# A change to a kernel

A Trainium2 kernel in raw Bass. Each change is traced through the code before it is run; then its result is given, and at the end why.

## The inputs

From the reference program:

~~~python
kernel_name = 'mk_xattn_ffn_d1_seqx_r2_861f9f'
~~~

The reference program's inputs, by name, type and shape:

~~~text
x: float32 [2, 2048, 512]
ctx_1024: float32 [2, 77, 512]
L0_xattn_Wq: float32 [512, 512]
L0_xattn_bq: float32 [512]
L0_xattn_Wk: float32 [512, 512]
L0_xattn_bk: float32 [512]
L0_xattn_Wv: float32 [512, 512]
L0_xattn_bv: float32 [512]
L0_xattn_Wo: float32 [512, 512]
L0_xattn_bo: float32 [512]
L0_ffn_w_gate: float32 [1408, 512]
L0_ffn_w_up: float32 [1408, 512]
L0_ffn_w_down: float32 [512, 1408]
~~~

## The kernel

This version passes the check below. Parts that the changes do not touch are left out, as marked.

~~~python
from collections import namedtuple
from contextlib import ExitStack
import numpy as np
import concourse.bass as bass
from concourse import mybir
F32 = mybir.dt.float32
F32R = mybir.dt.float32r
BF16 = mybir.dt.bfloat16
I16 = mybir.dt.int16
ACT = mybir.ActivationFunctionType
ALU = mybir.AluOpType
AX = mybir.AxisListType
P = 128
B, SEQ, E = 2, 2048, 512
CTX = 77
HEADS, HD = 16, 32
FF = 1408
EC = E // P
FC = FF // P
T = B * SEQ // P
# ... lines 21 to 29 left out
HALF_ROWS = HALF_HEADS * CTX
PV_CHUNKS = -(-HALF_ROWS // P)
VW = HD + 1
def pv_chunk(k):
    lo, hi = k * P, min((k + 1) * P, HALF_ROWS)
    return hi - lo, lo // CTX, (hi - 1) // CTX
PLACED = sum(pv_chunk(k)[2] - pv_chunk(k)[1] + 1 for k in range(PV_CHUNKS))
PV_HEADS = max(pv_chunk(k)[2] - pv_chunk(k)[1] + 1 for k in range(PV_CHUNKS))
BLK = 16
QMAX = 6.0
TINY = 1e-12
TIES_DOWN = 1.0 - 2.0 ** -23
EXP_MASK = 0x7F80
HALF_BIT = 0x0040
# ... lines 44 to 51 stand in the diff
def valid(t):
    return not isinstance(t, int) or 0 <= t < T
def reached(value):
    return not isinstance(value, int) or value > 0
def bcast(ap, n):
    return ap.unsqueeze(2).to_broadcast([ap.shape[0], ap.shape[1], n])
def blocks(ap):
    return ap.rearrange("p (b k) -> p b k", k=BLK)
class Part:
    def __init__(self, lo=None, hi=None):
        self.cols = slice(lo, hi)
        self.blocks = slice(lo and lo // BLK, hi and hi // BLK)
ALL = Part()
class Quant:
    def __init__(self, ctx, nc, name, n):
        nb = n // BLK
        sb = lambda s, shape, dt=F32: ctx.enter_context(nc.sbuf_tensor(f"{name}_{s}", shape, dt))
        sem = lambda s: ctx.enter_context(nc.semaphore(f"{name}_{s}"))
# ... lines 70 to 74 left out
        self.z_ready, self.shifted_ready = sem("z_ready"), sem("shifted_ready")
        self.magic_ready, self.sum_ready, self.grid_ready = sem("magic_ready"), sem("sum_ready"), sem("grid_ready")
    def block_max(self, v, src, part=ALL):
        v.tensor_reduce(self.amax[:, part.blocks], blocks(src[:, part.cols]), AX.X, ALU.max,
                        apply_absolute_value=True).then_inc(self.amax_ready, 1)
    def block_scale(self, v, done, factor=1.0 / QMAX, part=ALL):
        v.wait_ge(self.amax_ready, done)
        v.tensor_scalar(self.scale[:, part.blocks], self.amax[:, part.blocks], factor, TINY,
                        ALU.mult, ALU.max).then_inc(self.scale_ready, 1)
    def invert(self, v, done, part=ALL):
        v.wait_ge(self.scale_ready, done)
        v.reciprocal(self.inv[:, part.blocks], self.scale[:, part.blocks]).then_inc(self.inv_ready, 1)
    def negate(self, v, done, factor=1.0, part=ALL):
        v.wait_ge(self.inv_ready, done)
        v.tensor_scalar(self.ninv[:, part.blocks], self.inv[:, part.blocks], factor, -TIES_DOWN,
                        ALU.mult, ALU.mult).then_inc(self.ninv_ready, 1)
    def divide(self, v, done, src, part=ALL):
        v.wait_ge(self.ninv_ready, done)
        v.tensor_tensor(blocks(self.z[:, part.cols]), blocks(src[:, part.cols]), bcast(self.ninv[:, part.blocks], BLK),
                        ALU.mult).then_inc(self.z_ready, 1)
    def shift(self, s, done, part=ALL):
        s.wait_ge(self.z_ready, done)
        s.activation(self.magic[:, part.cols], self.z[:, part.cols], ACT.Copy, scale=ULP_SHIFT).then_inc(self.shifted_ready, 1)
    def make_magic(self, v, done, part=ALL):
        v.wait_ge(self.shifted_ready, done)
        magic = self.magic[:, part.cols].bitcast(I16)
        v.tensor_scalar(magic, magic, EXP_MASK, HALF_BIT, ALU.bitwise_and, ALU.bitwise_or).then_inc(self.magic_ready, 1)
    def add_magic(self, v, done, part=ALL):
        v.wait_ge(self.magic_ready, done)
        v.scalar_tensor_tensor(out=self.z[:, part.cols], in0=self.magic[:, part.cols], scalar=ULP_FLOOR,
                               in1=self.z[:, part.cols], op0=ALU.max, op1=ALU.add).then_inc(self.sum_ready, 1)
    def take_magic(self, v, done, part=ALL):
        v.wait_ge(self.sum_ready, done)
        v.scalar_tensor_tensor(out=self.z[:, part.cols], in0=self.magic[:, part.cols], scalar=ULP_FLOOR,
                               in1=self.z[:, part.cols], op0=ALU.max, op1=ALU.subtract).then_inc(self.grid_ready, 1)
    def rescale(self, v, done, out, part=ALL):
        v.wait_ge(self.grid_ready, done)
        return v.tensor_tensor(blocks(out[:, part.cols]), blocks(self.z[:, part.cols]),
                               bcast(self.scale[:, part.blocks], BLK), ALU.mult)
def split_matmuls(pe, out, pairs, rhs_slice=None):
    n = len(pairs)
    last = None
    for i, (lh, ll, rh, rl) in enumerate(pairs):
        pe.matmul(out, lh, rh, start=(i == 0), stop=False)
        pe.matmul(out, lh, rl, start=False, stop=False)
        last = pe.matmul(out, ll, rh, start=False, stop=(i == n - 1))
    return last
ROW = 2 * FF
KEPT = 3 * P
ROOM = ROW - KEPT
class Setup:
    def __init__(self, nc):
        with ExitStack() as sctx:
            def row(*tiles):
                sctx.enter_context(nc.sbuf_tensor(f"kept_{tiles[0][0]}", [P, KEPT], F32))
                made = [sctx.enter_context(nc.sbuf_tensor(name, shape, F32)) for name, shape in tiles]
                used = sum(int(np.prod(shape[1:])) for _, shape in tiles)
                sctx.enter_context(nc.sbuf_tensor(f"left_{tiles[0][0]}", [P, ROOM - used], F32))
# ... lines 133 to 137 left out
class Shared:
    def __init__(self, ctx, nc):
        sb = lambda name, shape, dt=F32: ctx.enter_context(nc.sbuf_tensor(name, shape, dt))
        self.setup = Setup(nc)
        self.wguh, self.wgul = sb("wguh", [P, EC, 2 * FF], F32R), sb("wgul", [P, EC, 2 * FF], F32R)
        self.ident = sb("ident", [P, P])
# ... lines 144 to 150 left out
        self.xn_ps = ctx.enter_context(nc.psum_tensor("xn_ps", [P, 512], F32))
        self.x1_stored, self.wd_stored = ctx.enter_context(nc.semaphore("x1_stored")), ctx.enter_context(nc.semaphore("wd_stored"))
GU_PIECES = 2 * FC
PIECES = GU_PIECES + FC
BY_DMA = 3
class FfnInput:
    def __init__(self, ctx, nc, k):
        sb = lambda name, shape: ctx.enter_context(nc.sbuf_tensor(name, shape, F32))
        sem = lambda name: ctx.enter_context(nc.semaphore(name))
# ... lines 160 to 167 left out
        self.xqT_done, self.xqh_ready, self.xql_ready = sem("xqT_done"), sem("xqh_ready"), sem("xql_ready")
# ... lines 169 to 174 left out
    def norm_stats(self, dve, t):
        dve.wait_ge(self.x1_loaded, 16 * (t + 1))
        dve.bn_stats(self.stats[:], self.x1(t)).then_inc(self.stats_ready, 1)
        dve.wait_ge(self.stats_ready, 1)
        dve.wait_ge(self.stats_ready, t + 1)
        dve.bn_aggr(self.mv[:], self.stats[:]).then_inc(self.mv_ready, 1)
    def scalars(self, pool, t):
        pool.wait_ge(self.mv_ready, t + 1)
        pool.tensor_tensor(self.nmean[:], self.mv[:, 0:1], self.k.minus_one[:], ALU.mult).then_inc(self.nmean_ready, 1)
# ... lines 184 to 189 left out
        pool.tensor_tensor(self.rstd_q[:], self.rstd[:], self.k.over_qmax[:], ALU.mult).then_inc(self.rstd_q_ready, 1)
    def centre(self, act, t):
        act.wait_ge(self.nmean_ready, t + 1)
        act.wait_ge(self.x1_loaded, 16 * (t + 1))
        if reached(t):
            act.wait_ge(self.quant.z_ready, PIECES + t)
        act.activation(self.k.xn[:], self.x1(t), ACT.Identity, bias=self.nmean[:, 0:1], scale=1.0).then_inc(self.xc_ready, 1)
    def block_max(self, dve, t):
        dve.wait_ge(self.xc_ready, t + 1)
        self.quant.block_max(dve, self.k.xn[:])
# ... lines 200 to 206 left out
    def grid(self, dve, t):
        dve.wait_ge(self.quant.sum_ready, PIECES + t + 1)
        dve.scalar_tensor_tensor(out=self.quant.magic[:], in0=self.quant.magic[:], scalar=ULP_FLOOR, in1=self.quant.z[:],
                                 op0=ALU.max, op1=ALU.subtract).then_inc(self.quant.grid_ready, 1)
# ... lines 211 to 216 left out
    def transpose(self, pe, t):
        pe.wait_ge(self.xq_ready, t + 1)
        if reached(t):
            pe.wait_ge(self.xql_ready, t)
        for c in range(EC):
            last = pe.transpose(self.k.xn_ps[:, c * P:(c + 1) * P], self.turned(t)[:, c * P:(c + 1) * P], self.k.ident[:])
        last.then_inc(self.xqT_done, 1)
    def high(self, act, t):
        act.wait_ge(self.xqT_done, t + 1)
        act.activation(self.k.xnh[:].rearrange("p c k -> p (c k)"), self.k.xn_ps[:], ACT.Copy).then_inc(self.xqh_ready, 1)
    def low(self, dve, t):
        dve.wait_ge(self.xqh_ready, t + 1)
        dve.tensor_tensor(self.k.xnl[:].rearrange("p c k -> p (c k)"), self.k.xn_ps[:],
                          self.k.xnh[:].rearrange("p c k -> p (c k)").bitcast(F32), ALU.subtract).then_inc(self.xql_ready, 1)
Parts = namedtuple("Parts", "sp pool pe act dve")
Over = namedtuple("Over", "q_done q_taken probsT_taken att_ready wo_done x1_ready xb_ready")
def attention(nc, keep, k, f, x, ctx_in, Wq, bq, Wk, bk, Wv, bv, Wo, bo, w_gate, w_up, w_down, x1_dram, wd_dram, ws_dram):
    with ExitStack() as ctx:
        sb = lambda name, shape, dt=F32: ctx.enter_context(nc.sbuf_tensor(name, shape, dt))
        ps = lambda name, shape: ctx.enter_context(nc.psum_tensor(name, shape, F32))
        sem = lambda name: keep.enter_context(nc.semaphore(name))
        TP = 3
        ident = k.ident
# ... lines 240 to 248 left out
        xin, xn, xnh, xnl, w_q, wquant, xn_ps = k.xin, k.xn, k.xnh, k.xnl, k.w_q, k.quant, k.xn_ps
        w_in = sb("w_in", [P, 2, E])
        grid_t = sb("grid_t", [P, 2, EC, P], BF16)
        w_rows, w_wide = sb("w_rows", [E // BLK, P]), sb("w_wide", [P, EC * P])
# ... lines 253 to 278 left out
        q_ps = ps("q_ps", [P, 512])
        s_ps = ps("s_ps", [P, S_BANKS, 512])
        o_ps = ps("o_ps", [P, 2, 512])
        w_ps = ps("w_ps", [P, 512])
# ... lines 283 to 297 left out
        pv_done, rsum_ready, att_ready = sem("pv_done"), sem("rsum_ready"), sem("att_ready")
# ... lines 299 to 306 left out
        def run(eng, iteration, a):
            for lo, hi in LOOPS + [(LAST + 1, LAST + 1)]:
                for one in range(a, lo):
                    iteration(one, one + 2)
                if lo < hi:
                    with eng.Fori(lo, hi) as i:
                        iteration(i, i + 2, down=(lo >= GU_PIECES))
                a = hi
        def piece(n):
            return not isinstance(n, int) or 0 <= n < PIECES
# ... lines 317 to 320 left out
        def sp_part(sp):
# ... lines 322 to 330 left out
            def load_piece(n):
                if n >= 2:
                    sp.wait_ge(wquant.z_ready, n - 1)
# ... lines 334 to 355 left out
            def scales_in(n):
# ... lines 357 to 359 left out
                sp.dma_start(w_wide[:], ws_dram.rearrange("b c k -> b (c k)").unsqueeze(1).to_broadcast(
                    [P // BLK, BLK, EC * P])).then_inc(w_wide_loaded, 16)
# ... lines 362 to 379 left out
            sp.dma_start(bv_all[:], bv.rearrange("(a n) -> a n", a=1).to_broadcast(bv_all.shape)).then_inc(bv_loaded, 16)
            sp.dma_start(bo_all[:], bo.rearrange("(a n) -> a n", a=1).to_broadcast(bo_all.shape)).then_inc(rows_loaded, 16)
# ... lines 382 to 389 left out
            for b in range(B):
                sp.wait_ge(v_ready, b + 1)
                for c in range(PV_CHUNKS):
                    rows, h0, h1 = pv_chunk(c)
                    for h in range(h0, h1 + 1):
                        lo, hi = max(h * CTX, c * P), min((h + 1) * CTX, c * P + rows)
                        sp.dma_start(vbd[lo - c * P:hi - c * P, b, :, c, (h - h0) * VW:(h - h0 + 1) * VW],
                                     vext[lo - h * CTX:hi - h * CTX, b, :, h, :]).then_inc(v_placed[b], 16)
# ... lines 398 to 414 left out
        def pool_part(pool):
# ... lines 416 to 431 left out
            def scale_turned(n):
# ... lines 433 to 437 left out
                pool.tensor_tensor(w_q[:].rearrange("p (c k) -> p c k", k=P), grid_t[:, n % 2],
                                   w_wide[:].rearrange("p (c k) -> p c k", k=P), ALU.mult).then_inc(wq_ready, 1)
# ... lines 440 to 449 left out
            pool.memset(ident[:], 0.0).then_inc(ident_zero, 1)
# ... lines 451 to 481 left out
        def pe_part(pe, first_gate, first_up):
# ... lines 483 to 543 left out
            def transpose_scales(n):
                pe.wait_ge(wquant.scale_ready, n + 1)
                pe.wait_ge(xnl_ready, min(n, T) if isinstance(n, int) else n)
                pe.transpose(xn_ps[0:E // BLK, 0:P], wquant.scale[:], ident[:]).then_inc(w_rows_done, 1)
            def transpose_att(t):
                pe.wait_ge(att_ready, 2 * (t + 1))
# ... lines 550 to 601 left out
            def probs_v(t):
                pe.wait_ge(pT_ready, S_BANKS * (t + 1))
                if reached(t):
                    pe.wait_ge(att_ready, 2 * t)
# ... lines 606 to 668 left out
        def act_part(act):
            def att_high(t):
# ... lines 671 to 673 left out
                act.activation(ath[:].rearrange("p c k -> p (c k)"), w_ps[:], ACT.Copy).then_inc(ath_ready, 1)
            def q_copy(t):
# ... lines 676 to 678 left out
                act.activation(q[:], q_ps[:], ACT.Copy).then_inc(q_copied, 1)
            def piece_high(n, down):
# ... lines 681 to 694 left out
                act.activation(dst, src[:].rearrange("p (c k) -> p c k", k=P), ACT.Copy).then_inc(wh_ready, 1)
            def scale_rows(n):
# ... lines 697 to 699 left out
                act.activation(w_rows[:], xn_ps[0:E // BLK, 0:P], ACT.Copy).then_inc(w_rows_ready, 1)
            def probs_copy(t):
                if reached(t):
                    act.wait_ge(pv_done, 2 * t)
                for bank in range(S_BANKS):
                    n0, n1 = 4 * bank, min(4 * bank + 4, 2 * PV_CHUNKS)
                    act.wait_ge(pT_done, S_BANKS * t + bank + 1)
                    act.activation(probsT[:, n0:n1, :].rearrange("p c k -> p (c k)"), s_ps[:, bank, 0:(n1 - n0) * P],
                                   ACT.Copy).then_inc(pT_ready, 1)
            def xn_high(t):
# ... lines 710 to 712 left out
                act.activation(xnh[:].rearrange("p c k -> p (c k)"), xn_ps[:], ACT.Copy).then_inc(xnh_ready, 1)
# ... lines 714 to 723 left out
            def iteration(a, n, down=None):
                down = n - 1 >= GU_PIECES if isinstance(n, int) else down
                if first_input(a, 0):
                    act.wait_ge(xnT_done, T)
                    f.centre(act, 0)
                if first_input(a, 1):
                    f.centre(act, 1)
                if first_input(a, 2):
                    f.centre(act, 2)
                if valid(a):
                    q_copy(a)
                if valid(a - 2):
                    att_high(a - 2)
                if valid(a - 1):
                    probs_copy(a - 1)
                if piece(n):
                    if not isinstance(n, int) or n > BY_DMA:
# ... lines 741 to 746 left out
                if valid(a + 1):
                    xn_high(a + 1)
                if valid(a):
# ... lines 750 to 752 left out
                if by_dma(n):
                    scale_rows(n)
# ... lines 755 to 757 left out
            def weight_high(i):
                for n in range(i * EC, (i + 1) * EC):
                    act.wait_ge(wt_done, n + 1)
                    act.activation((wkt, wqh, wvt, woh)[i][:, n % EC, :], tp[:, n % TP, :], ACT.Copy).then_inc(wth_ready, 1)
# ... lines 762 to 776 left out
        def dve_part(dve):
# ... lines 778 to 788 left out
            def xn_low(t):
                dve.wait_ge(xnh_ready, t + 1)
                dve.tensor_tensor(xnl[:].rearrange("p c k -> p (c k)"), xn_ps[:],
# ... lines 792 to 807 left out
            def normalise_att(t):
                if reached(t):
                    dve.wait_ge(atT_done, t)
                for half in range(2):
                    heads = slice(half * HALF_HEADS, (half + 1) * HALF_HEADS)
                    o = o_ps[:, half, 0:HALF_HEADS * VW].rearrange("p (h w) -> p h w", w=VW)
                    dve.wait_ge(pv_done, 2 * t + half + 1)
                    dve.reciprocal(rsum[:, heads].unsqueeze(2), o[:, :, HD:VW]).then_inc(rsum_ready, 1)
                    dve.wait_ge(rsum_ready, 2 * t + half + 1)
                    dve.tensor_tensor(att[:, half * 256:(half + 1) * 256].rearrange("p (h d) -> p h d", d=HD),
                                      o[:, :, 0:HD], bcast(rsum[:, heads], HD), ALU.mult).then_inc(att_ready, 1)
            def norm_stats(t):
                dve.wait_ge(x_loaded, 16 * (t + 1))
                dve.bn_stats(stats[:], xin[:, t % RING, :]).then_inc(stats_ready, 1)
                dve.wait_ge(stats_ready, 1)
                dve.wait_ge(stats_ready, t + 1)
                dve.bn_aggr(mv[:], stats[:]).then_inc(mv_ready, 1)
            def norm_apply(t):
# ... lines 826 to 828 left out
                dve.tensor_scalar(xn[:], xin[:, t % RING, :], mv[:, 0:1], rstd[:, 0:1],
                                  ALU.subtract, ALU.mult).then_inc(xn_ready, 1)
            def piece_low(n, down):
# ... lines 832 to 837 left out
                src = w_q if by_dma(n) else xn_ps
# ... lines 839 to 844 left out
            def iteration(a, n, down=None):
                down = n - 2 >= GU_PIECES if isinstance(n, int) else down
                w = w_in[:, n % 2, :]
                u = a - T + 1
                if piece(n):
                    dve.wait_ge(piece_loaded, 16 * (n + 1))
                    wquant.block_max(dve, w)
                if first_input(a, 0, 1, 2):
                    f.block_max(dve, u)
                if valid(a - 2):
# ... lines 855 to 862 left out
                if piece(n):
                    if not isinstance(n, int) or n > BY_DMA:
# ... lines 865 to 868 left out
                if valid(a):
# ... lines 870 to 878 left out
                if first_input(a, 2):
                    f.grid(dve, u)
                if valid(a + 1):
# ... lines 882 to 886 left out
                if valid(a - 2):
# ... lines 888 to 890 left out
                if valid(a):
                    score_max(a)
                if valid(a + 2):
                    norm_stats(a + 2)
                elif a - T + 2 in (0, 1, 2):
                    f.norm_stats(dve, a - T + 2)
                if valid(a - 1):
                    normalise_att(a - 1)
                if valid(a + 2):
# ... lines 900 to 902 left out
            def biases():
# ... lines 904 to 907 left out
                dve.tensor_scalar(bkc[:], s_ps[:, 2, 8:8 + EC], SCALE, None, ALU.mult).then_inc(small_ready, 1)
            def keys():
# ... lines 910 to 912 left out
                for b in range(B):
                    for i in range(4):
                        r = slice(i * HD, (i + 1) * HD)
                        last = dve.scalar_tensor_tensor(
                            out=kbd[r, b, :, i * CTX:(i + 1) * CTX],
                            in0=kp[r].rearrange("p a (c s) -> p (a c) s", c=2)[:, :, b * CTX:(b + 1) * CTX],
                            scalar=SCALE, in1=bcast(bkc[r, :], CTX), op0=ALU.mult, op1=ALU.add)
# ... lines 920 to 927 left out
            def weight_low(i):
                hi, lo = ((wqh, wql), (woh, wol))[i // 2]
                for n in range(i * EC, (i + 1) * EC):
                    dve.wait_ge(wth_ready, n + 1)
                    dve.tensor_tensor(lo[:, n % EC, :], tp[:, n % TP, :], hi[:, n % EC, :].bitcast(F32),
                                      ALU.subtract).then_inc(wtl_ready, 1)
            def piece_scales(n):
                dve.wait_ge(piece_loaded, 16 * (n + 1))
                wquant.block_max(dve, w_in[:, n % 2, :])
# ... lines 937 to 946 left out
            dve.tensor_copy(ident16[:], ident[:])
            norm_stats(0)
# ... lines 949 to 952 left out
            norm_stats(1)
# ... lines 954 to 964 left out
            norm_stats(2)
# ... lines 966 to 972 left out
            run(dve, iteration, 1)
        over = Over(q_done, q_ready, pT_ready, att_ready, wo_done, x1_ready, xb_ready)
        return Parts(sp_part, pool_part, pe_part, act_part, dve_part), over
def feed_forward(nc, keep, k, f, over, x1_dram, wd_dram, st_dram, out):
    with ExitStack() as ctx:
# ... lines 978 to 984 stand in the diff
        hqh, hql = sb("hqh", [P, FC, P], F32R), sb("hql", [P, FC, P], F32R)
        y = sb("y", [P, 2, E])
        hquant = Quant(ctx, nc, "hquant", FF)
        hg = sb("hg", [P, FF], BF16)
        hgt = sb("hgt", [P, FC, P], BF16)
        xgt = sb("xgt", [P, EC, P], BF16)
        xf = k.w_q[:].rearrange("p (c k) -> p c k", k=P)
        scale_cols = sb("scale_cols", [P, SB])
# ... lines 993 to 1001 stand in the diff
        gate_done, up_done, silu_ready, hid_ready = (sem(n) for n in ("gate_done", "up_done", "silu_ready", "hid_ready"))
        cols_ready, rows_done, rows_ready = sem("cols_ready"), sem("rows_done"), sem("rows_ready")
        rows_stored, wide_loaded, hgt_loaded = sem("rows_stored"), sem("wide_loaded"), sem("hgt_loaded")
        xgt_loaded, xf_ready = sem("xgt_loaded"), sem("xf_ready")
        x_wide_loaded, first_cols_ready = sem("x_wide_loaded"), sem("first_cols_ready")
        hqf_ready, hqh_ready, hql_ready = sem("hqf_ready"), sem("hqh_ready"), sem("hql_ready")
        last_ready, lastT_done, lasth_ready, lastl_ready = (sem(n) for n in (
            "last_ready", "lastT_done", "lasth_ready", "lastl_ready"))
        down_done, y_ready, y_stored = sem("down_done"), sem("y_ready"), sem("y_stored")
        x1_t = x1_dram.rearrange("(t p) d -> t p d", p=P)
        out_t = out.rearrange("b (t p) d -> (b t) p d", p=P)
# ... lines 1013 to 1019 stand in the diff
            return not isinstance(t, int) or 2 <= t < T
        def rounded(a):
            if not isinstance(a, int):
                return a + 2
            return {0: 3, 1: None}.get(a, a + 2 if a + 2 < T else None)
        def halves_of(t):
            if isinstance(t, int) and t == 1:
                return hqh[:, 0:EC, :], hql[:, 0:EC, :]
            return xqh, xql
        def is_end(t):
            return isinstance(t, int) and t == END
        def is_pen(t):
            return isinstance(t, int) and t == END - 1
        LOOP_FROM, LOOP_TO = 4, T - 2
        WD_PARTS = [(0, 6), (6, 9), (9, FC)]
        MID = HQ_GROUPS[1][1]
        penh, penl = (w[:, 1, 0:FF].rearrange("p (c k) -> p c k", k=P) for w in (k.wguh, k.wgul))
        def high_of(t):
            return lasth if is_end(t) else penh if is_pen(t) else hqh[:]
        def low_of(t):
            return lastl if is_end(t) else penl if is_pen(t) else hql[:]
        def sum_of(t):
            return u_ps[:, 1, :] if is_end(t) else u_ps[:, 0, :] if is_pen(t) else d_ps[:]
# ... lines 1043 to 1047 left out
            for a in range(LOOP_TO, T):
                iteration(a)
        def attention_over(eng):
            eng.wait_ge(over.wo_done, T)
            eng.wait_ge(over.x1_ready, T)
# ... lines 1053 to 1058 stand in the diff
                pe.wait_ge(f.xql_ready, 1)
# ... lines 1060 to 1072 stand in the diff
            def store(t):
                sp.wait_ge(y_ready, t + 1)
                if reached(t):
                    sp.wait_ge(y_stored, 16 * t)
                sp.dma_start(out_t[t], y[:, t % 2, :]).then_inc(y_stored, 16)
# ... lines 1078 to 1085 stand in the diff
                if reached(t):
                    sp.wait_ge(hqf_ready, t)
                sp.dma_start_transpose(hgt[:], hg[:]).then_inc(hgt_loaded, 16)
            def x_scales_in(t):
# ... lines 1090 to 1104 stand in the diff
            def x_transposed(t):
                sp.wait_ge(xquant.grid_ready, PIECES + t + 1)
                if reached(t - 2):
                    sp.wait_ge(xf_ready, t - 2)
                sp.dma_start_transpose(xgt[:], xquant.magic[:]).then_inc(xgt_loaded, 16)
            attention_over(sp)
            for a in range(T + 3):
                if valid(a - 3):
                    store(a - 3)
                    if a - 3 + RING < T:
# ... lines 1115 to 1121 stand in the diff
                    grid_transposed(a - 1)
                if a == 1:
                    load_down(1)
                if direct(a + 2):
                    x_transposed(a + 2)
# ... lines 1127 to 1129 left out
        def pool_part(pool):
            def iteration(a):
                if rounded(a) is not None:
                    f.scalars(pool, rounded(a))
            run(pool, iteration)
        def pe_part(pe):
            def gate(t, c):
                if c == 0:
# ... lines 1138 to 1155 stand in the diff
                pe.wait_ge(cols_ready, t + 1)
                if reached(t):
# ... lines 1158 to 1174 stand in the diff
                    if is_pen(t) or is_end(t):
                        pe.wait_ge(hid_ready, GU * T)
                    elif reached(t):
                        pe.wait_ge(y_ready, t)
                    else:
                        pe.wait_ge(over.x1_ready, T)
# ... lines 1181 to 1183 left out
                high, low, total = high_of(t), low_of(t), sum_of(t)
                for g, (first, end) in enumerate(HQ_GROUPS):
                    for c in range(max(first, c0), min(end, c1)):
                        if not reached(t) and c in [first_of for first_of, _ in WD_PARTS]:
                            pe.wait_ge(wd_loaded[[first_of for first_of, _ in WD_PARTS].index(c)], 16)
                        if is_end(t) and c == first:
                            pe.wait_ge(lasth_ready, g + 1)
                            pe.wait_ge(lastl_ready, g + 1)
                        pe.matmul(total, high[:, c, :], wd[:, 0, c, :], start=(c == 0), stop=False)
                        pe.matmul(total, high[:, c, :], wd[:, 1, c, :], start=False, stop=False)
                        summed = pe.matmul(total, low[:, c, :], wd[:, 0, c, :], start=False, stop=(c == FC - 1))
# ... lines 1195 to 1224 stand in the diff
        def act_part(act):
            def silu_of_gate(t, c):
# ... lines 1227 to 1235 stand in the diff
                    act.wait_ge(rows_done, t)
                turned = scale_cols[:].rearrange("p (b c) -> p b c", c=SC)
                last = act.activation(turned[:, :, 0:FC], hquant.scale[:].rearrange("p (c b) -> p b c", c=FC), ACT.Copy)
                if reached(t) and direct(t + 2):
                    act.wait_ge(xquant.scale_ready, PIECES + t + 3)
                    last = act.activation(turned[:, :, FC:SC], xquant.scale[:].rearrange("p (c b) -> p b c", c=EC), ACT.Copy)
                last.then_inc(cols_ready, 1)
            def turn_first_scales():
                attention_over(act)
                act.wait_ge(xquant.scale_ready, PIECES + 3)
                turned = scale_cols[:].rearrange("p (b c) -> p b c", c=SC)
                act.activation(turned[:, :, FC:SC], xquant.scale[:].rearrange("p (c b) -> p b c", c=EC),
                               ACT.Copy).then_inc(first_cols_ready, 1)
            def scale_rows_out(t):
# ... lines 1250 to 1256 stand in the diff
                    act.wait_ge(up_done, GU * T)
                elif reached(t):
                    act.wait_ge(down_done, t)
                else:
                    act.wait_ge(up_done, GU * 2)
                act.activation(high_of(t), hqf[:], ACT.Copy).then_inc(hqh_ready, 1)
# ... lines 1263 to 1269 stand in the diff
                act.activation(xqh[:], xf, ACT.Copy).then_inc(f.xqh_ready, 1)
            def first_high():
                act.wait_ge(f.xqT_done, 2)
                act.activation(halves_of(1)[0].rearrange("p c k -> p (c k)"), k.xn_ps[:], ACT.Copy).then_inc(f.xqh_ready, 1)
            def iteration(a):
                first = isinstance(a, int) and a < 3
                x = rounded(a)
                if looped(a - 1):
                    turn_scales(a - 1)
                    if not first:
                        hquant.shift(act, a)
                if valid(a):
                    silu_of_gate(a, 0)
                if looped(a - 1):
                    scale_rows_out(a - 1)
                    if first:
# ... lines 1286 to 1313 stand in the diff
                if not reached(GU * t + c):
# ... lines 1315 to 1322 stand in the diff
                    dve.wait_ge(hgt_loaded, 16 * t)
                dve.scalar_tensor_tensor(out=hg[:], in0=hquant.magic[:], scalar=ULP_FLOOR, in1=hquant.z[:],
# ... lines 1325 to 1331 stand in the diff
                dve.tensor_tensor(low_of(t), hqf[:], high_of(t).bitcast(F32), ALU.subtract).then_inc(hql_ready, 1)
# ... lines 1333 to 1341 stand in the diff
                hquant.divide(dve, done, hid[:], part)
            def round_last(part, done):
                hquant.make_magic(dve, done, part)
                hquant.add_magic(dve, done, part)
                hquant.take_magic(dve, done, part)
                hquant.rescale(dve, done, hquant.z[:], part).then_inc(last_ready, 1)
            def add_residual(t):
                dve.wait_ge(down_done, t + 1)
                if reached(t - 1):
                    dve.wait_ge(y_stored, 16 * (t - 1))
# ... lines 1352 to 1358 stand in the diff
                dve.tensor_tensor(xql[:], xf, xqh[:].bitcast(F32), ALU.subtract).then_inc(f.xql_ready, 1)
            def first_low():
                attention_over(dve)
                dve.wait_ge(f.xqh_ready, 2)
                dve.tensor_tensor(halves_of(1)[1].rearrange("p c k -> p (c k)"), k.xn_ps[:],
                                  halves_of(1)[0].rearrange("p c k -> p (c k)").bitcast(F32),
# ... lines 1365 to 1374 stand in the diff
                    hquant.invert(dve, done)
                    hquant.negate(dve, done)
                    hquant.divide(dve, done, hid[:])
                if looped(a - 2):
                    hq_full(a - 2)
                if valid(a - 3):
                    add_residual(a - 3)
                if second:
                    dve.wait_ge(hquant.z_ready, done)
                    gate_times_up(a, 0)
# ... lines 1385 to 1401 stand in the diff
                    if reached(a):
                        dve.wait_ge(cols_ready, a)
                    else:
# ... lines 1405 to 1444 stand in the diff
        return Parts(sp_part, pool_part, pe_part, act_part, dve_part), first_gate, first_up
def program(nc, x, ctx_in, Wq, bq, Wk, bk, Wv, bv, Wo, bo, w_gate, w_up, w_down, out):
    x1_dram = nc.dram_tensor("x1_dram", (B * SEQ, E), F32, kind="Internal").ap()
    wd_dram = nc.dram_tensor("wd_dram", (P, 2, FC, E), F32, kind="Internal").ap()
    st_dram = nc.dram_tensor("st_dram", (P // BLK, SC * P), F32, kind="Internal").ap()
    ws_dram = nc.dram_tensor("ws_dram", (P // BLK, EC, P), F32, kind="Internal").ap()
    with ExitStack() as ctx:
        k = Shared(ctx, nc)
        f = FfnInput(ctx, nc, k)
        att, over = attention(nc, ctx, k, f, x, ctx_in, Wq, bq, Wk, bk, Wv, bv, Wo, bo, w_gate, w_up, w_down, x1_dram,
                              wd_dram, ws_dram)
        ffn, first_gate, first_up = feed_forward(nc, ctx, k, f, over, x1_dram, wd_dram, st_dram, out)
# ... lines 1457 to 1493 left out
~~~

## The check

Each version is built for the chip and then run in the instruction-level simulator with its race detector on. The run must end, and the outputs must be finite and agree with the reference within bounds. A version can fail by a data race, a semaphore race, a deadlock, NaN or inf, wrong values, a read of memory that it has not written, or a refusal by the build. The simulator fills memory that was never written with NaN and refuses most reads of bytes that still belong to an earlier tile. The race detector takes semaphore waits and drains, with what follows from them, as order. Queue order serves between TensorE's matmuls and transposes, except in the row-tile case below; on another engine it does not order a compute instruction's write after an earlier compute instruction's read, whatever the distance. It also counts as data races, when nothing orders them, two engines on one PSUM bank and 32-partition quadrant, reads included; two matmuls from different row tiles of one tiling mode into one bank and quadrant; and two Pool instructions in which different Q7 cores both read or both write the same 16 partitions, the cores being counted from each operand's start partition. A wait on an engine's compute instruction covers its earlier compute instructions. Most reads of SBUF or PSUM bytes last written under another tensor's name are refused, padding included.

## Change 1, to the kernel above

~~~diff
--- before.py
+++ after.py
@@ -44,8 +44,8 @@
 ULP_SHIFT = 2.0 ** 22
 ULP_FLOOR = 1.5 * ULP_SHIFT
 RING = 5
-GU_N = 352
-GU = FF // GU_N
+GU_COLS = [(0, 512), (512, 1024), (1024, FF)]
+GU = len(GU_COLS)
 HQ_GROUPS = [(0, 4), (4, 8), (8, FC)]
 SC = FC + EC
 SB = SC * P // BLK
@@ -978,7 +978,6 @@
         sb = lambda name, shape, dt=F32: ctx.enter_context(nc.sbuf_tensor(name, shape, dt))
         sem = lambda name: keep.enter_context(nc.semaphore(name))
         ident = k.ident
-        silu = sb("silu", [P, 2, GU_N])
         hid = sb("hid", [P, FF])
         wd = sb("wd", [P, 2, FC, E], F32R)
         hqf = sb("hqf", [P, FC, P])
@@ -993,9 +992,8 @@
         scale_rows = sb("scale_rows", [SB, P])
         scale_wide = sb("scale_wide", [P, SC, P])
         ps = lambda name, shape: ctx.enter_context(nc.psum_tensor(name, shape, F32))
-        g_ps = ps("g_ps", [P, 2, 512])
-        u_ps = ps("u_ps", [P, 2, 512])
-        hq_ps = ps("hq_ps", [P, 2, 4, P])
+        g_ps = ps("g_ps", [P, GU, 512])
+        u_ps = ps("u_ps", [P, GU, 512])
         d_ps = ps("d_ps", [P, E])
         wd_loaded = [sem(f"wd_loaded{i}") for i in range(3)]
         xqh, xql, xquant = k.xnh, k.xnl, k.quant
@@ -1013,7 +1011,7 @@
         NG = len(HQ_GROUPS)
         END = T - 1
         lasth, lastl = (w[:, 0, 0:FF].rearrange("p (c k) -> p c k", k=P) for w in (k.wguh, k.wgul))
-        FIRST_PART, LAST_PART = Part(None, 2 * GU_N), Part(2 * GU_N, None)
+        FIRST_PART, LAST_PART = Part(None, GU_COLS[1][1]), Part(GU_COLS[1][1], None)
         def looped(t):
             return not isinstance(t, int) or 0 <= t < END
         def direct(t):
@@ -1053,6 +1051,14 @@
             eng.wait_ge(over.xb_ready, T)
             eng.wait_ge(k.wd_stored, 16 * FC)
             eng.wait_ge(k.x1_stored, 16 * T)
+        def gate_of(c):
+            lo, hi = GU_COLS[c]
+            return g_ps[:, c, 0:hi - lo], slice(lo, hi)
+        def up_of(c):
+            lo, hi = GU_COLS[c]
+            return u_ps[:, c, 0:hi - lo], slice(FF + lo, FF + hi)
+        def last_ps(g):
+            return g_ps[:, g % 2, :].rearrange("p (c k) -> p c k", k=P)
         def first_gate(pe, c):
             if c == 0:
                 pe.wait_ge(f.xqh_ready, 1)
@@ -1060,13 +1066,13 @@
                 pe.wait_ge(over.q_taken, T)
             else:
                 pe.wait_ge(over.probsT_taken, S_BANKS * T)
-            cols = slice(c * GU_N, (c + 1) * GU_N)
-            split_matmuls(pe, g_ps[:, c, 0:GU_N], [
+            total, cols = gate_of(c)
+            split_matmuls(pe, total, [
                 (xqh[:, d, :], xql[:, d, :], k.wguh[:, d, cols], k.wgul[:, d, cols]) for d in range(EC)
             ]).then_inc(gate_done, 1)
         def first_up(pe):
-            cols = slice(FF, FF + GU_N)
-            split_matmuls(pe, u_ps[:, 0, 0:GU_N], [
+            total, cols = up_of(0)
+            split_matmuls(pe, total, [
                 (xqh[:, d, :], xql[:, d, :], k.wguh[:, d, cols], k.wgul[:, d, cols]) for d in range(EC)
             ]).then_inc(up_done, 1)
         def sp_part(sp):
@@ -1078,8 +1084,8 @@
             def scales_out(t):
                 sp.wait_ge(rows_ready, t + 1)
                 if reached(t):
-                    sp.wait_ge(x_wide_loaded, 16 * (P // BLK) * t)
-                    sp.wait_ge(wide_loaded, 16 * (P // BLK) * t)
+                    sp.wait_ge(x_wide_loaded, 16 * t)
+                    sp.wait_ge(wide_loaded, 16 * t)
                 sp.dma_start(st_dram.rearrange("b (c k) -> (b c) k", k=P), scale_rows[:]).then_inc(rows_stored, 16)
             def grid_transposed(t):
                 sp.wait_ge(hquant.grid_ready, t + 1)
@@ -1090,15 +1096,14 @@
                 sp.wait_ge(rows_stored, 16 * (t + 1))
                 if reached(t):
                     sp.wait_ge(xf_ready, t)
-                for b in range(P // BLK):
-                    sp.dma_start(scale_wide[b * BLK:(b + 1) * BLK, FC:SC, :].rearrange("p c k -> p (c k)"),
-                                 st_dram[b:b + 1, FC * P:SC * P].to_broadcast([BLK, EC * P])).then_inc(x_wide_loaded, 16)
+                sp.dma_start(scale_wide[:, FC:SC, :].rearrange("p c k -> p (c k)"),
+                             st_dram[:, FC * P:SC * P].unsqueeze(1).to_broadcast([P // BLK, BLK, EC * P])).then_inc(x_wide_loaded, 16)
             def scales_in(t):
+                sp.wait_ge(rows_stored, 16 * (t + 1))
                 if reached(t):
                     sp.wait_ge(hqf_ready, t)
-                for b in range(P // BLK):
-                    sp.dma_start(scale_wide[b * BLK:(b + 1) * BLK, 0:FC, :].rearrange("p c k -> p (c k)"),
-                                 st_dram[b:b + 1, 0:FC * P].to_broadcast([BLK, FC * P])).then_inc(wide_loaded, 16)
+                sp.dma_start(scale_wide[:, 0:FC, :].rearrange("p c k -> p (c k)"),
+                             st_dram[:, 0:FC * P].unsqueeze(1).to_broadcast([P // BLK, BLK, FC * P])).then_inc(wide_loaded, 16)
             def load_down(part):
                 c0, c1 = WD_PARTS[part]
                 sp.dma_start(wd[:, :, c0:c1].bitcast(F32), wd_dram[:, :, c0:c1]).then_inc(wd_loaded[part], 16)
@@ -1115,7 +1120,8 @@
                         f.load(sp, a - 3 + RING, x1_t[a - 3 + RING])
                 if looped(a - 1):
                     scales_out(a - 1)
-                    x_scales_in(a - 1)
+                    if direct(a + 1):
+                        x_scales_in(a - 1)
                     if a == 2:
                         load_down(2)
                     scales_in(a - 1)
@@ -1138,18 +1144,20 @@
                     pe.wait_ge(f.xqh_ready, t + 1)
                     pe.wait_ge(f.xql_ready, t + 1)
                 high, low = halves_of(t)
-                cols = slice(c * GU_N, (c + 1) * GU_N)
-                if reached(GU * t + c - 1):
-                    pe.wait_ge(silu_ready, GU * t + c - 1)
-                split_matmuls(pe, g_ps[:, c % 2, 0:GU_N], [
+                total, cols = gate_of(c)
+                if reached(t):
+                    pe.wait_ge(silu_ready, GU * (t - 1) + c + 1)
+                split_matmuls(pe, total, [
                     (high[:, d, :], low[:, d, :], k.wguh[:, d, cols], k.wgul[:, d, cols]) for d in range(EC)
                 ]).then_inc(gate_done, 1)
             def up(t, c):
                 high, low = halves_of(t)
-                cols = slice(FF + c * GU_N, FF + (c + 1) * GU_N)
-                if reached(GU * t + c - 1):
-                    pe.wait_ge(hid_ready, GU * t + c - 1)
-                split_matmuls(pe, u_ps[:, c % 2, 0:GU_N], [
+                total, cols = up_of(c)
+                if reached(t):
+                    pe.wait_ge(hid_ready, GU * (t - 1) + c + 1)
+                else:
+                    pe.wait_ge(over.att_ready, 2 * T)
+                split_matmuls(pe, total, [
                     (high[:, d, :], low[:, d, :], k.wguh[:, d, cols], k.wgul[:, d, cols]) for d in range(EC)
                 ]).then_inc(up_done, 1)
             def scales_transposed(t):
@@ -1158,17 +1166,15 @@
                     pe.wait_ge(rows_ready, t)
                 else:
                     pe.wait_ge(first_cols_ready, 1)
-                    pe.wait_ge(over.att_ready, 2 * T)
-                pe.transpose(hq_ps[0:SB, 0, 0, :], scale_cols[:], ident[:]).then_inc(rows_done, 1)
+                    pe.wait_ge(f.xql_ready, 2)
+                pe.transpose(k.xn_ps[0:SB, 0:P], scale_cols[:], ident[:]).then_inc(rows_done, 1)
             def last_transposed(g):
-                pe.wait_ge(last_ready, 1 if g == 0 else 2)
-                if g < 2:
-                    pe.wait_ge(rows_ready, END)
-                else:
-                    pe.wait_ge(lastl_ready, g - 1)
+                pe.wait_ge(last_ready, 1 if g < 2 else 2)
+                if g == 2:
+                    pe.wait_ge(lastl_ready, 1)
                 c0, c1 = HQ_GROUPS[g]
                 for c in range(c0, c1):
-                    transposed = pe.transpose(hq_ps[:, g % 2, c - c0, :], hquant.z[:, c * P:(c + 1) * P], ident[:])
+                    transposed = pe.transpose(last_ps(g)[:, c - c0, :], hquant.z[:, c * P:(c + 1) * P], ident[:])
                 transposed.then_inc(lastT_done, 1)
             def down(t, c0=0, c1=FC):
                 if c0 == 0:
@@ -1195,30 +1201,29 @@
                 if c1 == FC:
                     summed.then_inc(down_done, 1)
             def iteration(a):
+                early = isinstance(a, int) and a < 3
                 if valid(a) and reached(a):
                     gate(a, 0)
+                if looped(a - 1) and not early:
+                    scales_transposed(a - 1)
+                if valid(a) and reached(a):
                     up(a, 0)
-                third = isinstance(a, int) and a == 2
-                if looped(a - 1) and not third:
+                if looped(a - 1) and early:
                     scales_transposed(a - 1)
                 if valid(a):
                     if reached(a):
                         gate(a, 1)
-                    if third:
-                        scales_transposed(a - 1)
                     up(a, 1)
                     if not reached(a):
                         f.transpose(pe, 1)
                     gate(a, 2)
                     up(a, 2)
-                    gate(a, 3)
-                    up(a, 3)
                 if valid(a - 2):
                     down(a - 2)
             run(pe, iteration)
             last_transposed(0)
+            last_transposed(1)
             down(END - 1, 0, MID)
-            last_transposed(1)
             last_transposed(2)
             down(END - 1, MID, FC)
             down(END)
@@ -1227,9 +1232,10 @@
                 if not reached(GU * t + c):
                     act.wait_ge(over.q_done, T)
                 act.wait_ge(gate_done, GU * t + c + 1)
-                if reached(GU * t + c - 1):
-                    act.wait_ge(hid_ready, GU * t + c - 1)
-                act.activation(silu[:, c % 2, :], g_ps[:, c % 2, 0:GU_N], ACT.Silu).then_inc(silu_ready, 1)
+                if reached(t):
+                    act.wait_ge(hquant.z_ready, t)
+                total, cols = gate_of(c)
+                act.activation(hid[:, cols], total, ACT.Silu).then_inc(silu_ready, 1)
             def turn_scales(t):
                 act.wait_ge(hquant.scale_ready, t + 1)
                 if reached(t):
@@ -1250,7 +1256,7 @@
                 act.wait_ge(rows_done, t + 1)
                 if reached(t):
                     act.wait_ge(rows_stored, 16 * t)
-                act.activation(scale_rows[:], hq_ps[0:SB, 0, 0, :], ACT.Copy).then_inc(rows_ready, 1)
+                act.activation(scale_rows[:], k.xn_ps[0:SB, 0:P], ACT.Copy).then_inc(rows_ready, 1)
             def hq_high(t):
                 act.wait_ge(hqf_ready, t + 1)
                 if is_pen(t):
@@ -1263,7 +1269,7 @@
             def last_high(g):
                 act.wait_ge(lastT_done, g + 1)
                 c0, c1 = HQ_GROUPS[g]
-                act.activation(lasth[:, c0:c1, :], hq_ps[:, g % 2, 0:c1 - c0, :], ACT.Copy).then_inc(lasth_ready, 1)
+                act.activation(lasth[:, c0:c1, :], last_ps(g)[:, 0:c1 - c0, :], ACT.Copy).then_inc(lasth_ready, 1)
             def x_high(t):
                 act.wait_ge(xf_ready, t - 1)
                 act.wait_ge(up_done, GU if isinstance(t, int) and t == 2 else GU * t)
@@ -1286,28 +1292,29 @@
                         hquant.shift(act, a)
                 if looped(a - 2):
                     hq_high(a - 2)
+                if x is not None and reached(a):
+                    f.centre(act, x)
                 if valid(a):
                     silu_of_gate(a, 1)
                 if not reached(a):
                     turn_first_scales()
                     first_high()
                 if x is not None:
-                    f.centre(act, x)
+                    if not reached(a):
+                        f.centre(act, x)
                     act.wait_ge(xgt_loaded, 16 * (x - 2))
                     xquant.shift(act, PIECES + x + 1)
                 if valid(a):
                     silu_of_gate(a, 2)
                 if is_end(a):
                     hquant.shift(act, T, FIRST_PART)
-                if valid(a):
-                    silu_of_gate(a, 3)
                 if direct(a + 1):
                     x_high(a + 1)
             run(act, iteration)
             hq_high(END - 1)
             last_high(0)
+            last_high(1)
             hquant.shift(act, T + 1, LAST_PART)
-            last_high(1)
             last_high(2)
         def dve_part(dve):
             def gate_times_up(t, c):
@@ -1315,8 +1322,8 @@
                     dve.wait_ge(over.q_done, T)
                 dve.wait_ge(silu_ready, GU * t + c + 1)
                 dve.wait_ge(up_done, GU * t + c + 1)
-                dve.tensor_tensor(hid[:, c * GU_N:(c + 1) * GU_N], u_ps[:, c % 2, 0:GU_N], silu[:, c % 2, :],
-                                  ALU.mult).then_inc(hid_ready, 1)
+                lo, hi = GU_COLS[c]
+                dve.tensor_tensor(hid[:, lo:hi], up_of(c)[0], hid[:, lo:hi], ALU.mult).then_inc(hid_ready, 1)
             def grid(t):
                 dve.wait_ge(hquant.sum_ready, t + 1)
                 if reached(t):
@@ -1325,7 +1332,7 @@
                                          op0=ALU.max, op1=ALU.subtract).then_inc(hquant.grid_ready, 1)
             def hq_full(t):
                 dve.wait_ge(hgt_loaded, 16 * (t + 1))
-                dve.wait_ge(wide_loaded, 16 * (P // BLK) * (t + 1))
+                dve.wait_ge(wide_loaded, 16 * (t + 1))
                 dve.tensor_tensor(hqf[:], hgt[:], scale_wide[:, 0:FC, :], ALU.mult).then_inc(hqf_ready, 1)
             def hq_low(t):
                 dve.wait_ge(hqh_ready, t + 1)
@@ -1333,9 +1340,10 @@
             def last_low(g):
                 dve.wait_ge(lasth_ready, g + 1)
                 c0, c1 = HQ_GROUPS[g]
-                dve.tensor_tensor(lastl[:, c0:c1, :], hq_ps[:, g % 2, 0:c1 - c0, :], lasth[:, c0:c1, :].bitcast(F32),
+                dve.tensor_tensor(lastl[:, c0:c1, :], last_ps(g)[:, 0:c1 - c0, :], lasth[:, c0:c1, :].bitcast(F32),
                                   ALU.subtract).then_inc(lastl_ready, 1)
             def divide_last(part, done):
+                hquant.block_max(dve, hid[:], part)
                 hquant.block_scale(dve, done, part=part)
                 hquant.invert(dve, done, part=part)
                 hquant.negate(dve, done, part=part)
@@ -1352,7 +1360,7 @@
                 dve.tensor_tensor(y[:, t % 2, :], sum_of(t), f.x1(t), ALU.add).then_inc(y_ready, 1)
             def x_full(t):
                 dve.wait_ge(xgt_loaded, 16 * (t - 1))
-                dve.wait_ge(x_wide_loaded, 16 * (P // BLK) * (t - 1))
+                dve.wait_ge(x_wide_loaded, 16 * (t - 1))
                 dve.tensor_tensor(xf, xgt[:], scale_wide[:, FC:SC, :], ALU.mult).then_inc(xf_ready, 1)
             def x_low(t):
                 dve.wait_ge(f.xqh_ready, t + 1)
@@ -1365,10 +1373,13 @@
                                   ALU.subtract).then_inc(f.xql_ready, 1)
             def iteration(a):
                 h, x = looped(a - 1), rounded(a)
-                second, third = (isinstance(a, int) and a == one for one in (1, 2))
+                first, second = (isinstance(a, int) and a == one for one in (0, 1))
                 done = a
                 if h:
                     hquant.block_max(dve, hid[:])
+                if direct(a) and not (isinstance(a, int) and a == 2):
+                    x_low(a)
+                if h:
                     if reached(a - 1):
                         dve.wait_ge(cols_ready, a - 1)
                     hquant.block_scale(dve, done)
@@ -1385,17 +1396,18 @@
                 if h:
                     hquant.make_magic(dve, done)
                     hquant.add_magic(dve, done)
+                    grid(a - 1)
+                if x is not None and not first:
+                    f.norm_stats(dve, x)
                 if valid(a) and not second:
                     gate_times_up(a, 0)
-                if h:
-                    grid(a - 1)
-                if x is not None:
+                if first:
                     f.norm_stats(dve, x)
-                if valid(a):
                     gate_times_up(a, 1)
-                if not reached(a):
                     first_low()
-                if third:
+                if second:
+                    gate_times_up(a, 1)
+                if looped(a - 2):
                     hq_low(a - 2)
                 if x is not None:
                     f.block_max(dve, x)
@@ -1405,40 +1417,32 @@
                         dve.wait_ge(first_cols_ready, 1)
                     f.invert(dve, x)
                     f.divide(dve, x)
-                if looped(a - 2) and not third:
-                    hq_low(a - 2)
-                if valid(a):
-                    gate_times_up(a, 2)
-                if x is not None:
                     xquant.make_magic(dve, PIECES + x + 1)
                     xquant.add_magic(dve, PIECES + x + 1)
+                if valid(a) and not first and not second:
+                    gate_times_up(a, 1)
+                if x is not None:
+                    f.grid(dve, x)
                 if direct(a + 1):
                     x_full(a + 1)
-                if x is not None:
-                    f.grid(dve, x)
                 if second:
                     x_low(a + 1)
                 if is_end(a):
                     dve.wait_ge(hid_ready, GU * a + 2)
                     dve.wait_ge(cols_ready, END)
-                    hquant.block_max(dve, hid[:], FIRST_PART)
                     divide_last(FIRST_PART, T)
+                    hq_full(END - 1)
                     round_last(FIRST_PART, T)
-                    hq_full(END - 1)
                 if valid(a):
-                    gate_times_up(a, 3)
-                if direct(a + 1) and not second:
-                    x_low(a + 1)
-                if valid(a):
+                    gate_times_up(a, 2)
                     dve.wait_ge(hid_ready, GU * (a + 1))
             run(dve, iteration)
-            hquant.block_max(dve, hid[:], LAST_PART)
             hq_low(END - 1)
             divide_last(LAST_PART, T + 1)
             last_low(0)
+            last_low(1)
             round_last(LAST_PART, T + 1)
             add_residual(T - 3)
-            last_low(1)
             last_low(2)
             add_residual(T - 2)
             add_residual(T - 1)
~~~

### Trace

1. Inventory.
- Constants: `GU_N`/4 pieces become `GU_COLS`/3 pieces (512, 512, 384).
- SBUF: `silu` goes, and `hid` now holds the silu.
- PSUM: `g_ps` and `u_ps` become 3 banks each, and `hq_ps` goes.
- `FIRST_PART` becomes columns 0:1024 and `LAST_PART` 1024:1408.
- `gate_of`, `up_of` and `last_ps` are new. `first_gate` and `first_up` use them.
- SP: eight broadcast DMAs become one for each half of `scale_wide`, counts drop from 128 to 16, `x_scales_in` becomes conditional, and `scales_in` gains a `rows_stored` wait.
- PE: new waits in `gate` and `up`; scale transposes go to `k.xn_ps`; last transposes go to `g_ps`; the order moves.
- ACT: silu goes to `hid` behind `z_ready`; `centre` moves earlier for a>0; `last_high(1)` precedes the last shift.
- DVE: in-place product; `x_low`, `norm_stats`, `hq_low`, `f.grid` and `hq_full(END - 1)` move; `block_max` enters `divide_last`.

2. PSUM space. `xn_ps` 1 + `g_ps` 3 + `u_ps` 3 + `d_ps` 1 = 8 banks of 2 KiB, all there are. A 512-column fp32 piece fills exactly one bank, the limit the Trainium skill's PSUM page gives for a matmul.

3. Who used those banks in attention? After `xn_ps` come q 1, s 3 (2·5 chunks, four to a bank), o 2, w 1, if the left-out lines add none. So g0=q, g1=s0, g2=s1, u0=s2, u1=o0, u2=o1, d=w. `first_gate` waits `q_taken` T for c=0 and `probsT_taken` 3T otherwise, which covers g1 and g2 on the later PE queue. The call sites of `first_gate` are left out; `iteration(0)` issues neither gate(0,0) nor gate(0,1), so both belong there.

4. Can `hid` overwrite live attention bytes? Before `attention_over`, ACT writes columns 0:1024, 4096 bytes from the region's start. The old `silu` and `hid` pieces wrote bytes up to 5632 there behind the same `q_done` T, ACT taking the first 2816. What lies there is in left-out lines; the new things are ACT's writes on 2816 to 4096 and DVE's in-place product on 0 to 2816, behind the same semaphore. Everything later that moved down is written after an `attention_over` on its engine: `first_low` in DVE trip 0, `turn_first_scales` in ACT trip 0, and the start of SP.

5. In-place `hid`. Writer: silu, waiting `hquant.z_ready, t`. The divide of tile t-1 runs in DVE trip t and makes z_ready t; `block_max` precedes it. For t=1 that is 1, for t=31 it is 31. The product waits silu_ready and up_done 3t+c+1. One input is PSUM and one is SBUF, so it is legal. `gate` waits silu_ready 3(t-1)+c+1 and `up` waits the same hid_ready count, so each bank's reader has finished.

6. Trip 0. PE: up(0,1), `f.transpose(1)`, gate(0,2), up(0,2). ACT: silu 0, silu 1, first scales, `first_high` (xqT_done 2), centre(3), shift, silu 2. DVE: product 0, norm_stats(3), product 1, `first_low`, the x=3 chain, f.grid(3), product 2. Could product 1 stall? up(0,1) needs att_ready 2T, which DVE issued in attention. No cycle appears.

7. Trip 1. DVE divides tile 0 (z_ready 1), takes product(1,0), then make_magic needs ACT's shift(1). That follows scale_rows_out(0), needing rows_done 1. PE's scales_transposed(0) comes after up(1,0), whose hid_ready 1 is met. It waits `f.xql_ready, 2`, so `first_low` and `first_high` are done with `xn_ps`. x_full(2) waits 16 and 16; x_low(2) waits xqh_ready 3 from x_high(2), after silu(1,2) and up_done 3. PE gets there without DVE's work after `x_low(2)`.

8. A middle trip, a=10. DVE starts with x_low(10), needing xqh_ready 11 from ACT trip 9, whose x_high waited up_done 30, so old `xql` readers are finished. Then divide, hq_full(8), residual 7, magic, grid(9), norm_stats(12), product 0. ACT: turn_scales(9) wants xquant.scale_ready PIECES+12, from x=11 in trip 9. PE: gate(10,0), scales_transposed(9), up(10,0). hq_low(8) waits hq_high(8), which stands after silu(10,0) and scale_rows_out(9). f.block_max waits centre(12), which follows. make_magic waits the shift after silu(10,1), so DVE may take product 1 after it. The shift's xgt_loaded 160 is x_transposed(11) in SP trip 9. The trip closes without a cycle.

9. Does x_full(11) overwrite `xf` while x_low(10) reads it? Between them DVE waits on its own scale_ready and others after x_low, which cover it. x_high's read is behind xqh_ready.

10. Trip 2 skips x_low (done in trip 1), and PE takes up(2,0) before scales_transposed(1). From PE, ACT's scale_rows_out(1) and shift(2) need only those. `rounded(2)`=4 gives xgt_loaded 32, x_transposed(3) in SP trip 1, needing xf_ready 1: present.

11. DMA. `st_dram[:, FC * P:SC * P].unsqueeze(1)` broadcasts [8,16,512] into [128,512], the form printed for `w_wide`; the other is [8,16,1408]. One outstanding DMA per semaphore: the next waits xf_ready or hqf_ready. Does skipping x_scales_in(30) break a count? x_scales_in(0..29) make 480, and scales_out(30) waits 16·30=480. scales_in(30) carries its own rows_stored 496.

12. The `xn_ps` reuse. SB=120 rows of 128 columns, K=128; later writes wait rows_ready t, after ACT's copy. All reads are under the name `xn_ps`.

13. The end, a=31. After product 1 DVE waits hid_ready 95 and cols_ready 31. block_max gives amax_ready 32, matching `done` T, and divide gives z_ready 32. hq_full(30) waits wide_loaded 496 and hgt_loaded 496; SP trip 31 needs hqf_ready 30, already made. round_last waits shifted 32, after silu(31,2), which needs gate_done 96; PE reaches it unaided. grid_ready is 31+1=32.

14. Tail. last_transposed(0) and (1) write g0 and g1 after last_ready 1. DVE had waited shifted_ready 32, which covers all silu reads. Groups 0 and 1 read z columns 0:1024, exactly FIRST_PART. Group 2 reuses g0 behind lastl_ready 1 and last_ready 2. ACT: hq_high(30) waits up_done 96 before overwriting `wguh`, then last_high(0), (1), shift 33, last_high(2). DVE: hq_low(30), divide 33, last_low(0), (1), round, residual 29, last_low(2). The orders agree. `sum_of` uses u0 and u1 behind hid_ready 96.

15. `centre` earlier still waits z_ready PIECES+t before overwriting `xn`.

16. Weighing. No fault was found. The riskiest access is ACT's silu into `hid` while the quantiser still reads the previous tile; `act.wait_ge(hquant.z_ready, t)` closes it. What remains is the unseen layout under early `hid`. The forecast is that the version passes.

Verdict before the run: it passes the check (chance of passing: 84 in 100).

### Result

The version passed the check. It also gave the right result on a Trainium2 chip.

## Why change 1 passed

A near version was refused by the build:

~~~text
AssertionError: ran out of SBUF while allocating tensor scale_wide (dt.float32[128, 15, 128]); need 7680B, have 4544B (base=224800, top=229344)
  line 1497, in kernel: program(nc, *args)
  line 1462, in program: ffn, first_gate, first_up = feed_forward(nc, ctx, k, f, over, x1_dram, wd_dram, st_dram, out)
  line 995, in feed_forward: scale_wide = sb("scale_wide", [P, SC, P])
  line 979, in <lambda>: sb = lambda name, shape, dt=F32: ctx.enter_context(nc.sbuf_tensor(name, shape, dt))
~~~

From that version to this one:

~~~diff
--- before.py
+++ after.py
@@ -46,5 +46,4 @@
 RING = 5
 GU_COLS = [(0, 512), (512, 1024), (1024, FF)]
-GU_N = 512
 GU = len(GU_COLS)
 HQ_GROUPS = [(0, 4), (4, 8), (8, FC)]
@@ -980,5 +979,4 @@
         sem = lambda name: keep.enter_context(nc.semaphore(name))
         ident = k.ident
-        silu = sb("silu", [P, GU, GU_N])
         hid = sb("hid", [P, FF])
         wd = sb("wd", [P, 2, FC, E], F32R)
@@ -1236,7 +1234,7 @@
                 act.wait_ge(gate_done, GU * t + c + 1)
                 if reached(t):
-                    act.wait_ge(hid_ready, GU * (t - 1) + c + 1)
+                    act.wait_ge(hquant.z_ready, t)
                 total, cols = gate_of(c)
-                act.activation(silu[:, c, 0:cols.stop - cols.start], total, ACT.Silu).then_inc(silu_ready, 1)
+                act.activation(hid[:, cols], total, ACT.Silu).then_inc(silu_ready, 1)
             def turn_scales(t):
                 act.wait_ge(hquant.scale_ready, t + 1)
@@ -1326,5 +1324,5 @@
                 dve.wait_ge(up_done, GU * t + c + 1)
                 lo, hi = GU_COLS[c]
-                dve.tensor_tensor(hid[:, lo:hi], up_of(c)[0], silu[:, c, 0:hi - lo], ALU.mult).then_inc(hid_ready, 1)
+                dve.tensor_tensor(hid[:, lo:hi], up_of(c)[0], hid[:, lo:hi], ALU.mult).then_inc(hid_ready, 1)
             def grid(t):
                 dve.wait_ge(hquant.sum_ready, t + 1)
~~~

The message gives the near version's limit. `scale_wide` needs 7680 B (15·128·4) and 4544 B are left (229344 − 224800), so it is 3136 B short. That version held `silu` as `[P, GU, GU_N]`, 3·512·4 = 6144 B per partition. Without it 4544 + 6144 − 7680 = 3008 B remain. The earlier passing kernel's `silu`, 2·352·4 = 2816 B, left 192 B by the same sum.

The saving puts the silu into `hid`, and that is where the version could most easily have broken: ACT writes tile t's silu over bytes that DVE's `block_max` and `divide` of tile t−1 read. The near version's `hid_ready` wait covers only the product, not those later reads. Here `act.wait_ge(hquant.z_ready, t)` stands before the write. The divide of tile t−1 makes that count, and a wait on it covers DVE's earlier `block_max`. The product then reads and writes the same `hid` columns behind `silu_ready` and `up_done`.

The `hid` writes with the old `hid_ready` wait were not run. The space rule comes from the message. That a wait on an engine's compute instruction covers its earlier compute instructions, and that queue order outside TensorE does not protect a read from a later write, come from the stated check.

The trace in hindsight. Step 5 decided it: silu waits `z_ready` t, and the divide of tile t−1 makes that count. Its samples, 1 for t=1 and 31 for t=31, recount correctly. One detail is wrong: step 8 says that DVE starts the trip with `x_low(10)`, but `hquant.block_max(dve, hid[:])` stands before it; the argument does not depend on it. Steps 2 to 14 counted PSUM banks, semaphores and, in step 4, the bytes under `hid`; none added up the SBUF total, where the near version failed. Step 1's "`silu` goes" implies the saving of 2816 B against the old kernel. Step 3 rested on left-out lines for the bank order and for the call sites of `first_gate`, and step 4 on them for what lies under `hid` early. The pass shows no fault from either in the simulator, and the correct chip result agrees with it.

To carry over. When a staging buffer is folded into its consumer's buffer to save SBUF, check that the new writer waits for the last read of the previous contents, here the divide, and add up in bytes what a kept staging buffer would cost.
